# A change to a kernel

A Trainium2 kernel in raw Bass. Each change is traced through the code before it is run; then its result is given, and at the end why.

## The inputs

From the reference program:

~~~python
kernel_name = 'mk_decoder_postln_d2_seqx_r8_3d9e60'
~~~

The reference program's inputs, by name, type and shape:

~~~text
x: float32 [4, 256, 256]
ctx_2048: float32 [4, 256, 256]
L0_attn_Wq: float32 [256, 2048]
L0_attn_Wk: float32 [256, 2048]
L0_attn_Wv: float32 [256, 2048]
L0_attn_Wo: float32 [2048, 256]
L0_xattn_decay: float32 [1, 16, 1]
L0_ffn_norm_w: float32 [256]
L0_ffn_gate_w: float32 [32, 256]
L0_ffn_w13: float32 [32, 256, 256]
L0_ffn_w2: float32 [32, 128, 256]
L0_ffn_shared_gate_w: float32 [256, 128]
L0_ffn_shared_up_w: float32 [256, 128]
L0_ffn_shared_down_w: float32 [128, 256]
L1_attn_w_q: float32 [256, 2048]
L1_attn_w_kv: float32 [256, 1024]
L1_attn_w_dense: float32 [2048, 256]
L1_xattn_Wi: float32 [768, 16]
L1_xattn_bi: float32 [16]
L1_xattn_Wf: float32 [768, 16]
L1_xattn_bf: float32 [16]
L1_xattn_ln_scale: float32 [256]
L1_ffn_gate_weight: float32 [64, 256]
L1_ffn_inv_mapping: int32 [8, 8]
L1_ffn_mask_up_W: float32 [8, 256, 8]
L1_ffn_gate_W: float32 [8, 176, 256]
L1_ffn_gate_qa: float32 [8, 8, 8, 256]
L1_ffn_gate_qb: float32 [8, 8, 176, 8]
L1_ffn_gate_scale: float32 [8, 176]
L1_ffn_up_W: float32 [8, 176, 256]
L1_ffn_up_qa: float32 [8, 8, 8, 256]
L1_ffn_up_qb: float32 [8, 8, 176, 8]
L1_ffn_up_scale: float32 [8, 176]
L1_ffn_down_W: float32 [8, 256, 176]
L1_ffn_down_qa: float32 [8, 8, 8, 176]
L1_ffn_down_qb: float32 [8, 8, 256, 8]
L1_ffn_down_scale: float32 [8, 256]
L1_ffn_sh_gate_W: float32 [352, 256]
L1_ffn_sh_up_W: float32 [352, 256]
L1_ffn_sh_down_W: float32 [256, 352]
~~~

## The kernel

This version passes the check below. Parts that the changes do not touch are left out, as marked.

~~~python
from contextlib import ExitStack
import concourse.bass as bass
from concourse import mybir
import numpy as np
P = 128
B, S, D = 4, 256, 256
T = B * S
NT = T // P
DC = D // P
QT = S // P
HALF = T // 2
H, HD = 16, 128
CAUSAL = P + S
# ... lines 14 to 22 left out
AX = mybir.AxisListType.X
def at_least(eng, sem, count):
    if isinstance(count, int) and count <= 0:
        return
    eng.wait_ge(sem, count)
class Shared:
    pass
class Memory:
# ... lines 31 to 33 left out
    def sb(self, name, shape, dt=F32):
        return self.stack.enter_context(self.nc.sbuf_tensor(name, shape, dt))
    def ps(self, name, shape, dt=F32):
        return self.stack.enter_context(self.nc.psum_tensor(name, shape, dt))
    def sem(self, name):
        if not self.sems:
            self.stack.callback(self.clear)
        self.sems.append(self.nc.alloc_semaphore(name=name))
# ... lines 42 to 46 left out
def product(pe, out, left, right, start=True, stop=True):
    pe.matmul(out, left[0], right[1], start=start, stop=False)
    pe.matmul(out, left[0], right[0], start=False, stop=False)
    return pe.matmul(out, left[1], right[0], start=False, stop=stop)
# ... lines 51 to 55 left out
class NormState:
# ... lines 57 to 75 left out
    def squares(self, act, tile):
        act.wait_ge(self.centred, tile + 1)
        at_least(act, self.squared, tile - 1)
        act.activation(self.sq[:, tile % 2, :], self.t[:, tile, :], ACT.Square, bias=self.nmean[:, tile:tile + 1],
                       accum_out=self.ssq[:, tile:tile + 1]).then_inc(self.squared, 1)
# ... lines 81 to 87 left out
    def apply(self, dve, tile):
        dve.wait_ge(self.rstd_done, tile + 1)
        dve.tensor_scalar(self.k.x[:, tile, :], self.t[:, tile, :], self.nmean[:, tile:tile + 1],
                          self.rstd[:, tile:tile + 1], ALU.add, ALU.mult).then_inc(self.normed, 1)
class WideNormState(NormState):
    LEAST, UNIT, MOST = 1e-15, 2.0 ** -64, 1e9
    def __init__(self, m, k, tag):
# ... lines 95 to 105 left out
        self.step = m.sem(f"{tag}_step")
        self.steps = 0
    def mean(self, dve, tile, eps=LN_EPS):
        one = slice(tile, tile + 1)
# ... lines 110 to 117 left out
        dve.tensor_scalar(self.scaled[:, one], self.amax[:, one], self.LEAST, None, ALU.max).then_inc(self.peaked_, 1)
# ... lines 119 to 121 left out
        dve.reciprocal(self.inv[:, one], self.scaled[:, one]).then_inc(self.inverted, 1)
# ... lines 123 to 127 left out
    def squares(self, act, tile):
        act.wait_ge(self.inverted, tile + 1)
        at_least(act, self.squared, tile - 1)
        act.activation(self.sq[:, tile % 2, :], self.t[:, tile, :], ACT.Square, scale=self.inv[:, tile:tile + 1],
                       accum_out=self.ssq[:, tile:tile + 1]).then_inc(self.squared, 1)
    def power(self, pool, tile):
        one = slice(tile, tile + 1)
        def chain(ins):
            self.steps += 1
            ins.then_inc(self.step, 1)
            pool.wait_ge(self.step, self.steps)
# ... lines 139 to 146 left out
    def apply(self, dve, tile):
        dve.wait_ge(self.rstd_done, tile + 1)
        dve.tensor_scalar(self.k.x[:, tile, :], self.t[:, tile, :], self.scaled[:, tile:tile + 1], None, ALU.mult
                          ).then_inc(self.normed, 1)
class Attend:
    PROBS = 4
    TURN, MIX, KEEP = 2, 3, 4
    def __init__(self, m, k, tag, spare):
        self.k = k
        spare = spare[:, 0:6, :].rearrange("p t d -> p (t d)")
        self.probs = spare.rearrange("p (r s) -> p r s", r=self.PROBS)
        self.nmax = m.sb(f"{tag}_nmax", [P, self.PROBS, QT])
        self.total = m.sb(f"{tag}_total", [P, self.PROBS, QT])
        self.rtotal = m.sb(f"{tag}_rtotal", [P, self.PROBS, QT])
        self.probsT = m.sb(f"{tag}_probsT", [P, 2, CAUSAL])
        self.score_ps = m.ps(f"{tag}_score_ps", [P, 2, 512])
        self.turn_ps = m.ps(f"{tag}_turn_ps", [P, 2, 512])
        self.mix_ps = m.ps(f"{tag}_mix_ps", [P, 2, 512])
        self.scored = m.sem(f"{tag}_scored")
        self.maxed = m.sem(f"{tag}_maxed")
        self.exped = m.sem(f"{tag}_exped")
        self.inverted = m.sem(f"{tag}_inverted")
        self.normed = m.sem(f"{tag}_normed")
        self.turned = m.sem(f"{tag}_turned")
        self.turned_kept = m.sem(f"{tag}_turned_kept")
        self.mixed = m.sem(f"{tag}_mixed")
        self.mixed_kept = m.sem(f"{tag}_mixed_kept")
    def scores(self, pe, n, b, q, key):
# ... lines 175 to 181 stand in the diff
                  ).then_inc(self.scored, 1)
    def turn(self, pe, n, b):
        r = b % 2
        pe.wait_ge(self.normed, n + 1)
        at_least(pe, self.turned_kept, n - 1)
        for j in range(3):
            last = pe.transpose(self.turn_ps[:, r, j * P:(j + 1) * P], self.probs[:, b, j * P:(j + 1) * P],
                                self.k.ident[:, :])
        last.then_inc(self.turned, 1)
# ... lines 191 to 197 left out
    def maxima(self, dve, n, b):
        r = b % 2
        dve.wait_ge(self.scored, n + 1)
        at_least(dve, self.exped, n - self.PROBS + 1)
        dve.tensor_reduce(self.nmax[:, b, 0:1], self.score_ps[:, r, 0:P], AX, ALU.max, negate=True)
        dve.tensor_reduce(self.nmax[:, b, 1:2], self.score_ps[:, r, P:P + S], AX, ALU.max, negate=True
                          ).then_inc(self.maxed, 1)
    def exps(self, act, n, b):
        r = b % 2
        act.wait_ge(self.maxed, n + 1)
        at_least(act, self.turned, n - self.PROBS + 1)
        act.activation(self.probs[:, b, 0:P], self.score_ps[:, r, 0:P], ACT.Exp, bias=self.nmax[:, b, 0:1],
                       accum_out=self.total[:, b, 0:1])
        act.activation(self.probs[:, b, P:P + S], self.score_ps[:, r, P:P + S], ACT.Exp, bias=self.nmax[:, b, 1:2],
                       accum_out=self.total[:, b, 1:2]).then_inc(self.exped, 1)
    def divide(self, dve, n, b):
        dve.wait_ge(self.exped, n + 1)
        dve.reciprocal(self.rtotal[:, b, :], self.total[:, b, :]).then_inc(self.inverted, 1)
# ... lines 216 to 219 left out
    def keep_turned(self, act, n, b):
        act.wait_ge(self.turned, n + 1)
        at_least(act, self.mixed, n - 1)
        act.activation(self.probsT[:, b % 2, :], self.turn_ps[:, b % 2, 0:CAUSAL], ACT.Copy).then_inc(self.turned_kept, 1)
    def mixed_out(self, b, head):
        return self.k.ctxT[:, bass.ds(head, 1), b * S:(b + 1) * S].rearrange("p a s -> p (a s)")
    def keep_mixed_act(self, act, n, b, head):
        act.wait_ge(self.mixed, n + 1)
        act.activation(self.mixed_out(b, head), self.mix_ps[:, b % 2, 0:S], ACT.Copy).then_inc(self.mixed_kept, 1)
# ... lines 229 to 234 stand in the diff
        ROT = 4
        w = m.sb("a0_w", [P, 2, 3, DC, HD])
        w_p = Parts(m, "a0_w", [P, 2, 2, DC, HD])
        x_h, x_l = m.sb("a0_x_h", [P, DC, T], F32R), m.sb("a0_x_l", [P, DC, T], F32R)
        qk = m.sb("a0_qk", [P, 2, 2, T])
        v = m.sb("a0_v", [P, 2, NT, HD])
# ... lines 241 to 244 left out
        at = Attend(m, k, "a0", k.y)
        squared = m.sem("a0_squared")
        x_high, x_low = m.sem("a0_x_high"), m.sem("a0_x_low")
        w_high, w_low = m.sem("a0_w_high"), m.sem("a0_w_low")
# ... lines 249 to 268 left out
        with nc.Block() as block:
# ... lines 270 to 283 left out
            def _(pe):
                def project(h, pair, par, c):
# ... lines 286 to 288 left out
                    else:
                        pe.wait_ge(w_low, 2 * h + PIECE[what] + 1)
                    if isinstance(h, int) and h == 0:
                        pe.wait_ge(x_low, DC * (half + 1))
# ... lines 293 to 382 left out
            def _(pool):
# ... lines 384 to 395 left out
                def cut_low(h, par):
                    for piece in range(2):
                        pool.wait_ge(w_high, 2 * h + piece + 1)
                        pool.tensor_tensor(w_p.l[:, par, piece], w[:, par, piece], w_p.h[:, par, piece], ALU.subtract
                                           ).then_inc(w_low, 1)
# ... lines 401 to 413 left out
            def _(act):
# ... lines 415 to 419 left out
                def cut_high(h, pair, par):
                    act.wait_ge(w_in[par], 48 * (pair + 1))
                    at_least(act, v_proj, 2 * (h - 1))
                    for piece in range(2):
                        act.activation(w_p.h[:, par, piece], w[:, par, piece], ACT.Copy).then_inc(w_high, 1)
# ... lines 425 to 435 left out
                rows = SLOTS // P // ZERO_DMAS
# ... lines 437 to 462 left out
SLOTS = E0 * CAP
ZERO_DMAS = 4
# ... lines 465 to 477 left out
        nmax, total, rtotal = (m.sb(f"r_{n}", [P, NT]) for n in ("nmax", "total", "rtotal"))
# ... lines 479 to 484 left out
        mask = m.sb("r_mask", [P, NT, E0], BF16)
# ... lines 486 to 496 left out
        step = m.sem("r_step")
        centred = m.sem("r_centred")
        scored = m.sem("r_scored")
# ... lines 500 to 744 left out
def layer0_experts(nc, k, I):
    RING = 4
    with ExitStack() as stack:
        m = Memory(nc, stack)
        rows = m.sb("e_rows", [P, RING, 2, D])
# ... lines 750 to 762 left out
        w_high, w_low = m.sem("e_w_high"), m.sem("e_w_low")
        stored = k.stored
        turned = m.sem("e_turned")
# ... lines 766 to 771 left out
        with nc.Block() as block:
# ... lines 773 to 812 left out
            def _(pool):
                def cut_low(e, r):
                    pool.wait_ge(w_high, e + 1)
                    pool.tensor_tensor(w13_p.l[:, r], w13[:, r], w13_p.h[:, r], ALU.subtract).then_inc(w_low, 1)
# ... lines 817 to 867 left out
            def _(act):
                def keep_rows(e, r):
                    act.wait_ge(turned, e + 1)
                    at_least(act, up_done, e - 1)
                    act.activation(rowsT.h[:, r % 2, :], turn_ps[:, r % 2, :], ACT.Copy).then_inc(rowsT_high, 1)
                def cut_high(e, r, rnd):
                    act.wait_ge(w_in[r], 16 * (rnd + 1))
                    at_least(act, up_done, e - RING + 1)
                    act.activation(w13_p.h[:, r], w13[:, r], ACT.Copy).then_inc(w_high, 1)
# ... lines 877 to 915 left out
def norm_tail(block, k, ln, turn_ps, turned, extra_pe=None, pe_after=None, act_after=None, act_first=None):
# ... lines 917 to 919 left out
    def _(act):
        if act_first:
            act_first(act)
        for t in range(NT + LAG + 1):
# ... lines 924 to 926 left out
            if u >= 0:
                act.wait_ge(turned, u + 1)
                act.activation(k.xT[:, :, u * P:(u + 1) * P],
                               turn_ps[:, u % 2, 0:D].rearrange("p (c s) -> p c s", c=DC), ACT.Copy
                               ).then_inc(k.xT_ready, 1)
# ... lines 932 to 936 left out
    def _(pe):
        if extra_pe:
            extra_pe(pe)
        for t in range(NT):
            pe.wait_ge(ln.normed, t + 1)
            if t >= 2:
                pe.wait_ge(k.xT_ready, base + t - 1)
            for c in range(DC):
                last = pe.transpose(turn_ps[:, t % 2, c * P:(c + 1) * P], k.x[:, t, c * P:(c + 1) * P], k.ident[:, :])
            last.then_inc(turned, 1)
            if pe_after and t:
                pe.wait_ge(k.xT_ready, base + t)
                pe_after(pe, t - 1)
        if pe_after:
            pe.wait_ge(k.xT_ready, base + NT)
# ... lines 952 to 955 left out
def layer1_prefetch(act, k, I):
    act.dma_start(k.w_kv[:, :, :], I["L1_attn_w_kv"].rearrange("(c p) e -> p c e", p=P)).then_inc(k.kv_in, 16)
# ... lines 958 to 963 left out
def layer1_attention(nc, k, I):
    UNITS = B * H
    STEPS = 2 * H
    with ExitStack() as stack:
        m = Memory(nc, stack)
# ... lines 969 to 978 stand in the diff
        w_high, w_low = m.sem("a1_w_high"), m.sem("a1_w_low")
        x_low = m.sem("a1_x_low")
# ... lines 981 to 1002 stand in the diff
                for step in range(STEPS):
                    at_least(sp, w_low, step - 1)
                    head = step % H
                    sp.dma_start(w[:, step % 2], I["L1_attn_w_q"][:, head * HD:(head + 1) * HD
                                                                  ].rearrange("(c p) d -> p c d", p=P)
                                 ).then_inc(w_in[step % 2], 16)
                    if step == 6:
                        layer1_loads(sp, k, I)
                    if step == 20:
                        sp.wait_ge(job_kept, number["k", 7] + 1)
                        sp.dma_start(k.spread_w, I["spread"]).then_inc(k.spread_in, 16)
                sp.wait_ge(at.turned, UNITS)
# ... lines 1015 to 1017 left out
            def _(pool):
# ... lines 1019 to 1023 left out
                def cut_low(step):
                    pool.wait_ge(w_high, step + 1)
                    pool.tensor_tensor(w_p.l[:, step % 2], w[:, step % 2], w_p.h[:, step % 2], ALU.subtract
                                       ).then_inc(w_low, 1)
                gather(0)
                gather(1)
                ln.power(pool, 0)
                gather(2)
# ... lines 1032 to 1039 stand in the diff
                gather(5)
                cut_low(3)
                ln.power(pool, 4)
                gather(6)
                cut_low(4)
                cut_low(5)
# ... lines 1046 to 1056 left out
            def _(pe):
                def job(kind, which):
# ... lines 1059 to 1061 left out
                    if kind == "x":
                        pe.wait_ge(ln.normed, which + 1)
                        for c in range(DC):
                            last = pe.transpose(out[:, c * P:(c + 1) * P], k.x[:, which, c * P:(c + 1) * P],
                                                k.ident[:, :])
                    elif kind == "v":
                        pe.wait_ge(k.xT_ready, xT_base + which + 1)
                        if which == 0:
                            pe.wait_ge(k.kv_in, 16)
# ... lines 1071 to 1076 stand in the diff
                        for c in range(DC):
                            last = pe.matmul(out, k.w_kv[:, c, g * HD:(g + 1) * HD],
                                             k.xT[:, c, half * HALF:(half + 1) * HALF], start=c == 0, stop=c == DC - 1)
                    else:
                        half = which // H
                        pe.wait_ge(w_low, which + 1)
                        pe.wait_ge(x_low, 4 * half + 4)
# ... lines 1084 to 1086 left out
                    last.then_inc(job_done, 1)
                def mix(u):
                    step, head, b = of(u)
                    g = head // HPG
                    at.mix(pe, u, u % 4, lambda j: v[:, 2 * b + j, g * HD:(g + 1) * HD])
                for one in first:
# ... lines 1093 to 1103 stand in the diff
                    if u >= at.TURN:
                        at.turn(pe, u - at.TURN, (u - at.TURN) % 4)
                    if u >= at.MIX:
                        mix(u - at.MIX)
                at.turn(pe, UNITS - 2, (UNITS - 2) % 4)
                mix(UNITS - 3)
                at.turn(pe, UNITS - 1, (UNITS - 1) % 4)
# ... lines 1111 to 1113 left out
            def _(dve):
                parts = [0]
                def add(t):
                    dve.wait_ge(fetched[t], TOP0 * 16)
                    for j in range(TOP0 - 1):
                        dve.scalar_tensor_tensor(k.y[:, t, :], got(t, j), k.weight[:, t, j:j + 1], k.y[:, t, :],
                                                 ALU.mult, ALU.add).then_inc(part, 1)
                        parts[0] += 1
                        dve.wait_ge(part, parts[0])
                    dve.scalar_tensor_tensor(ln.t[:, t, :], got(t, TOP0 - 1), k.weight[:, t, TOP0 - 1:TOP0],
# ... lines 1124 to 1145 stand in the diff
                    if u in ADD:
                        add(ADD[u])
                    if u in APPLY:
                        ln.apply(dve, APPLY[u])
                    if u in LOW:
                        low(LOW[u])
                at.divide(dve, UNITS - 1, (UNITS - 1) % 4)
                for u in range(UNITS - at.KEEP, UNITS):
                    step, head, b = of(u)
                    at.keep_mixed(dve, u, b, head)
            @block.scalar
            def _(act):
                def keep(kind, which):
                    i = number[kind, which]
                    from_ = job_ps[:, i % 2, :]
                    act.wait_ge(job_done, i + 1)
                    if kind == "x":
                        cells = slice(which * P, (which + 1) * P)
                        both = from_[:, 0:D].rearrange("p (c s) -> p c s", c=DC)
                        act.activation(k.xT[:, :, cells], both, ACT.Copy).then_inc(k.xT_ready, 1)
# ... lines 1166 to 1199 stand in the diff
                        ln.squares(act, SQUARE[u])
                at.keep_turned(act, UNITS - 2, (UNITS - 2) % 4)
                at.keep_turned(act, UNITS - 1, (UNITS - 1) % 4)
def layer1_project(nc, k, I):
    with ExitStack() as stack:
# ... lines 1205 to 1207 left out
        ln = NormState(m, k, "ln_d")
        projected = m.sem("p1_projected")
        c_high, c_low = m.sem("p1_c_high"), m.sem("p1_c_low")
        turned = m.sem("p1_turned")
        with nc.Block() as block:
# ... lines 1213 to 1227 left out
            def _(dve):
# ... lines 1229 to 1232 left out
                for t in range(NT):
                    dve.wait_ge(projected, t + 1)
                    dve.scalar_tensor_tensor(ln.t[:, t, :], y_ps[:, t % 2, 0:D], 1.0, k.x[:, t, :], ALU.mult,
                                             ALU.add, accum_out=ln.sum[:, t:t + 1]).then_inc(ln.summed, 1)
# ... lines 1237 to 1246 left out
LH, LW = 16, 16
# ... lines 1248 to 1250 left out
ROWS = P // B
GROUP = P // VW
# ... lines 1253 to 1257 left out
def layer1_gates(nc, k, I):
    with ExitStack() as stack:
# ... lines 1260 to 1265 left out
        nM, left, left2 = (m.sb(f"g_{n}", [P, CAUSAL]) for n in ("nM", "left", "left2"))
        parts = m.sb("g_parts", [P, 3, CAUSAL], BF16)
        x_p = Parts(m, "g_x", [P, DC, T])
# ... lines 1269 to 1271 left out
        x_high, x_low = m.sem("g_x_high"), m.sem("g_x_low")
        stacked, kept_a, kept_v = m.sem("g_stacked"), m.sem("g_kept_a"), m.sem("g_kept_v")
        gates = m.sem("g_gates")
        step = m.sem("g_step")
# ... lines 1276 to 1283 left out
        turned = m.sem("g_turned")
        kept = m.sem("g_kept")
        v_zero = m.sem("g_v_zero")
        with nc.Block() as block:
            @block.tensor
            def _(pe):
                pe.wait_ge(k.ctx1_in, k.ctx1_loads)
                pe.wait_ge(k.xT_ready, k.xT_count)
                for ps, w in ((f_ps, k.w_f), (i_ps, k.w_i)):
                    for b in range(B):
                        for c in range(GATE_K):
                            moving = k.xT if c < DC else k.cT
                            last = pe.matmul(ps[b * ROWS:(b + 1) * ROWS, 0:S], w[:, c, :],
                                             moving[:, c % DC, b * S:(b + 1) * S], start=c == 0, stop=c == GATE_K - 1,
                                             tile_position=(0, b * ROWS))
                    last.then_inc(gates, 1)
                for n in range(4 * STACKS):
# ... lines 1301 to 1303 left out
                    if n == 2 * STACKS:
                        pe.wait_ge(x_low, DC)
# ... lines 1306 to 1390 left out
class HeadNorm:
    STEPS = 12
# ... lines 1393 to 1403 left out
        self.step = m.sem("hn_step")
# ... lines 1405 to 1415 left out
    def do(self, dve, b, i):
# ... lines 1417 to 1420 left out
        if i == 0:
            dve.wait_ge(self.raw_kept, GROUPS_B * (b + 1))
            done = dve.scalar_tensor_tensor(self.rnorm[:, :, :], self.raw[:, :, :, LW], -1.0, self.raw[:, :, :, LW],
                                            ALU.mult, ALU.max)
        elif i == 1:
            done = dve.tensor_tensor(self.norm[:, :, :], self.rnorm[:, :, :], k.least[:, :, heads], ALU.max)
# ... lines 1427 to 1458 left out
        k, ln = self.k, self.k.ln_e
# ... lines 1460 to 1465 left out
        self.k, self.banks, self.first = k, banks, first
        self.base = k.xT_count - first
        self.turned = m.sem(f"{tag}_turned")
# ... lines 1469 to 1471 left out
        bank = self.banks[(t - self.first) % len(self.banks)]
# ... lines 1473 to 1477 left out
    def keep(self, act, t):
        k = self.k
        act.wait_ge(self.turned, t - self.first + 1)
        bank = self.banks[(t - self.first) % len(self.banks)]
        act.activation(k.xT[:, :, t * P:(t + 1) * P], bank[:, 0:D].rearrange("p (c s) -> p c s", c=DC), ACT.Copy
                       ).then_inc(k.xT_ready, 1)
EARLY = NT // 2
def layer1_lstm(nc, k, I):
    Z_RING, QK_RING = 2, 4
    DECS = 6
    STRIP = 4 * LW
    with ExitStack() as stack:
        m = Memory(nc, stack)
        hn, ln = k.hn, k.ln_e
        dec = m.sb("l_dec", [P, DECS, CAUSAL])
        C = k.wo1[:, 0:12, :].rearrange("p a d -> p (a d)").rearrange("p (r s) -> p r s", r=2 * GROUP)
# ... lines 1494 to 1505 left out
        exped = m.sem("l_exped")
# ... lines 1507 to 1512 left out
        turned = m.sem("l_turned")
# ... lines 1514 to 1668 left out
SPARE = 8 - TOP1
KR = K1 * R1
SIDE = E1 // 2
# ... lines 1672 to 1675 left out
def layer1_route(nc, k, I):
    with ExitStack() as stack:
        m = Memory(nc, stack)
        hn, ln = k.hn, k.ln_e
# ... lines 1680 to 1687 left out
        nmax, total, rtotal = (m.sb(f"s_{n}", [P, NT]) for n in ("nmax", "total", "rtotal"))
        logit, expo, hit = (m.sb(f"s_{n}", [P, NT, E1]) for n in ("logit", "expo", "hit"))
        scores, rest = (m.sb(f"s_{n}", [P, NT, E1 + SPARE]) for n in ("scores", "rest"))
        score, left = scores[:, :, 0:E1], rest[:, :, 0:E1]
# ... lines 1692 to 1709 left out
        exped = m.sem("s_exped")
# ... lines 1711 to 1725 left out
        step = m.sem("s_step")
# ... lines 1727 to 1735 left out
        with nc.Block() as block:
# ... lines 1737 to 1912 left out
            def _(dve):
# ... lines 1914 to 1973 left out
                def soft_rest(half):
                    for side in range(2):
                        cells = k.softT[side][SIDE:2 * SIDE, halves(half)]
# ... lines 1977 to 2020 left out
GU = 3
AT = GU * P
LOADS1 = 8
class ExpertWeights:
    def __init__(self, m, k, I):
        self.I = I
# ... lines 2027 to 2036 left out
        self.up, self.lora, self.down = (Parts(m, "m_up", [P, 2, DC, AT + P]), Parts(m, "m_lora", [P, 2, AT]),
                                         Parts(m, "m_down", [P, 2, 2, D]))
# ... lines 2039 to 2050 left out
        r, I, w_in = e % 2, self.I, self.w_in[e % 2]
# ... lines 2052 to 2065 left out
    def scale(self, pool, e):
# ... lines 2067 to 2097 left out
    def cut_mu_low(self, pool, e):
# ... lines 2099 to 2101 left out
        pool.tensor_tensor(rest, self.mu_w[2 * SIDE:3 * SIDE, e % 2, :], rest, ALU.subtract).then_inc(self.mu_low, 1)
        pool.wait_ge(self.mu_low, e + 1)
    def cut_up_low(self, pool, e):
        r = e % 2
        pool.wait_ge(self.up_high, e + 1)
        pool.tensor_tensor(self.up.l[:, r], self.up_w[:, r], self.up.h[:, r], ALU.subtract).then_inc(self.up_low, 1)
# ... lines 2108 to 2112 left out
    def cut_dqa_low(self, pool, e):
        r = e % 2
        pool.wait_ge(self.dqa_high, e + 1)
        pool.tensor_tensor(self.dqa.l[:, r], self.dqa_w[:, r], self.dqa.h[:, r], ALU.subtract).then_inc(self.dqa_low, 1)
# ... lines 2117 to 2124 left out
def layer1_experts(nc, k, I):
    with ExitStack() as stack:
        m = Memory(nc, stack)
        ew = k.ew
        up, lora, down, dqa, mu, rep = ew.up, ew.lora, ew.down, ew.dqa, ew.mu, ew.rep
        xe, xe_p = m.sb("m_xe", [P, DC, HALF]), Parts(m, "m_xe", [P, 2, DC, HALF])
        wrep = m.sb("m_wrep", [P, 2, HALF])
        aw, aw_p = m.sb("m_aw", [P, HALF]), Parts(m, "m_aw", [P, HALF])
# ... lines 2133 to 2137 left out
        gu_ps = m.ps("m_gu_ps", [P, GU, 512])
# ... lines 2139 to 2149 left out
        gu_done = m.sem("m_gu_done")
# ... lines 2151 to 2159 left out
        with nc.Block() as block:
# ... lines 2161 to 2175 left out
            def _(pe):
# ... lines 2177 to 2198 left out
                def gate_up(n, j):
                    for c in range(DC):
                        product(pe, gu_ps[:, j, :], up[:, n // 2 % 2, c, j * P:(j + 1) * P], xe_p[:, n % 2, c, :],
                                c == 0, False)
                def gate_up_lora(n):
# ... lines 2204 to 2212 stand in the diff
                    if n % 2 == 0:
                        pe.wait_ge(ew.dqa_low, n // 2 + 1)
                    for c, a in enumerate((act0_p, act1_p)):
                        pe.wait_ge(act_low, 2 * n + c + 1)
                        last = product(pe, xe_ps[:, 0, :], dqa[:, n // 2 % 2, c, :], a[:, n % 2, :], c == 0, c == 1)
# ... lines 2218 to 2251 left out
            def _(act):
# ... lines 2253 to 2258 left out
                def keep_aw(n):
                    act.wait_ge(aw_done, n + 1)
                    act.activation(aw_p.h[:, :], aw[:, :], ACT.Copy).then_inc(aw_high, 1)
                keep_xe(0)
                keep_aw(0)
                ew.cut_mu_high(act, 1)
                keep_xe(1)
                act.wait_ge(cleared, 1)
                for r in range(2):
# ... lines 2268 to 2276 stand in the diff
                    act.activation(act0_p.h[:, n % 2, :], act0[:, :], ACT.Copy).then_inc(act_high, 1)
                    act.wait_ge(act_done, 2 * n + 2)
                    act.activation(act1_p.h[0:KR, n % 2, :], act1[0:KR, :], ACT.Copy).then_inc(act_high, 1)
                    if n + 1 < N:
                        keep_aw(n + 1)
                    act.wait_ge(awd_done, n + 1)
                    act.activation(act1_p.h[KR:P, n % 2, :], act1[KR:P, :], ACT.Copy).then_inc(awd_high, 1)
# ... lines 2284 to 2294 left out
            def _(dve):
# ... lines 2296 to 2309 left out
                def weigh_rest(n):
                    dve.wait_ge(aw_high, n + 1)
                    dve.tensor_tensor(aw_p.l[:, :], aw[:, :], aw_p.h[:, :], ALU.subtract).then_inc(aw_low, 1)
                def add(n, q):
                    t = n % 2 * 4 + q
                    dve.wait_ge(down_done, 2 * n + q // 2 + 1)
                    at_least(dve, added, 4 * (n - 2) + q + 1)
                    dve.scalar_tensor_tensor(k.y[:, t, :], down_ps[:, q // 2, q % 2 * D:(q % 2 + 1) * D], k.scalar[:, t, n // 2:n // 2 + 1],
                                             k.y[:, t, :], ALU.mult, ALU.add).then_inc(added, 1)
                keep_xe(0)
                xe_rest(0)
                weigh(0)
                weigh_rest(0)
                keep_xe(1)
                xe_rest(1)
# ... lines 2325 to 2331 stand in the diff
                    dve.wait_ge(act_high, 2 * n + 1)
                    dve.tensor_tensor(act0_p.l[:, n % 2, :], act0[:, :], act0_p.h[:, n % 2, :], ALU.subtract
                                      ).then_inc(act_low, 1)
                    dve.wait_ge(act_high, 2 * n + 2)
                    dve.tensor_tensor(act1_p.l[0:KR, n % 2, :], act1[0:KR, :], act1_p.h[0:KR, n % 2, :], ALU.subtract
# ... lines 2337 to 2348 left out
                    dve.tensor_tensor(act1_p.l[KR:P, n % 2, :], act1[KR:P, :], act1_p.h[KR:P, n % 2, :],
                                      ALU.subtract).then_inc(awd_low, 1)
# ... lines 2351 to 2355 left out
def layer1_last_norm(nc, k, O):
    with ExitStack() as stack:
        m = Memory(nc, stack)
        ln = NormState(m, k, "ln_f")
        stored = k.y_stored
        y_out = O["y"].rearrange("b (t p) d -> p (b t) d", p=P)
        with nc.Block() as block:
            @block.vector
            def _(dve):
                for t in range(NT):
                    dve.tensor_scalar(ln.t[:, t, :], k.y[:, t, :], 1.0, 0.0, ALU.mult, ALU.add,
                                      accum_out=ln.sum[:, t:t + 1]).then_inc(ln.summed, 1)
# ... lines 2368 to 2449 left out
    after = np.where(np.arange(P)[:, None] > np.arange(P)[None, :], -1e30, 0.0)
# ... lines 2451 to 2453 left out
def layouts1(a):
# ... lines 2455 to 2459 left out
    def gate_bias(v):
        return np.tile(np.concatenate([v, z(ROWS - LH)]), B)[:, None]
# ... lines 2462 to 2468 left out
    lora = np.concatenate([tiles(gqb, np.zeros_like(uqb)), tiles(np.zeros_like(gqb), uqb)], 1)
# ... lines 2470 to 2479 left out
    return {"w_i": gate_rows(a["L1_xattn_Wi"]), "w_f": gate_rows(a["L1_xattn_Wf"]),
            "b_i": gate_bias(a["L1_xattn_bi"]), "b_f": gate_bias(a["L1_xattn_bf"]),
            "head_scale": np.tile(a["L1_xattn_ln_scale"], (P, 1)),
# ... lines 2483 to 2488 left out
def load_inputs(nc, k, I):
    k.x_loads = DC * 16
    first = [(k.cos_q, "cos_q"), (k.sin_q, "sin_q"), (k.cos_k, "cos_k"), (k.sin_k, "sin_k"),
             (k.ident_bf, "ident_bf"), (k.mask_bf, "mask_bf"), (k.ident, "ident")]
    k.n_first = 16 * len(first)
    with nc.Block() as block:
        @block.sync
        def _(sp):
            for c in range(DC):
                sp.dma_start(k.xT[:, c, :], I["xT"][c * P:(c + 1) * P, :]).then_inc(k.x_loaded, 16)
# ... lines 2499 to 2518 left out
def build(nc, I, O):
    with ExitStack() as stack:
# ... lines 2521 to 2523 left out
        k.xT = m.sb("xT", [P, DC, T])
        k.cT = m.sb("cT", [P, DC, T])
        k.ident = m.sb("ident", [P, P])
        k.ident_bf = m.sb("ident_bf", [P, P], BF16)
# ... lines 2528 to 2534 stand in the diff
        k.sh_up = m.sb("sh_up", [P, DC, 2 * I0])
        k.sh_down = m.sb("sh_down", [P, D])
        k.weight = m.sb("weight", [P, NT, TOP0])
        k.to_slot = m.sb("to_slot", [P, NT, TOP0], I32)
        k.from_slot = m.sb("from_slot", [P, NT, TOP0], I32)
        k.slots = nc.dram_tensor("slots", [SLOTS, D], F32, kind="Internal").ap()
        k.out_slots = nc.dram_tensor("out_slots", [SLOTS, D], F32, kind="Internal").ap()
# ... lines 2542 to 2545 left out
        k.xT_ready, k.hT_ready = m.sem("xT_ready"), m.sem("hT_ready")
# ... lines 2547 to 2568 left out
        k.w_kv, k.c_tok, k.wo = k.hT, k.h, k.wo1
# ... lines 2570 to 2580 left out
        k.v1 = mk.sb("v1", [P, NT, KV])
        layer1(nc, k, I, O)
def constants():
    freqs = (1.0 / 10000.0 ** (np.arange(0, HD, 2, dtype=np.float32) / HD)).astype(np.float32)
    ang = np.outer(np.arange(S, dtype=np.float32), freqs)
# ... lines 2586 to 2592 stand in the diff
            "ones_bf": np.ones((P, P), mybir.dt.np(BF16)),
            "iota_e": np.tile(np.arange(E0, dtype=np.float32), (P, 1))}
def layouts(a):
    c = np.ascontiguousarray
    return {"xT": c(a["x"].reshape(T, D).T), "ctxT": c(a["ctx_2048"].reshape(T, D).T),
            "decay": c(np.repeat(a["L0_xattn_decay"].reshape(H), D // H).reshape(DC, P).T),
            "norm_w": np.tile(a["L0_ffn_norm_w"], (P, 1)), "gate_wT": c(a["L0_ffn_gate_w"].T),
# ... lines 2600 to 2615 left out
    arrays, I = {}, {}
# ... lines 2617 to 2619 left out
        I[name] = nc.dram_tensor(f"in_{name}_dram", v.shape, mybir.dt.from_np(v.dtype), kind="ExternalInput").ap()
# ... lines 2621 to 2626 left out
~~~

## The check

Each version is built for the chip and then run in the instruction-level simulator with its race detector on. The run must end, and the outputs must be finite and agree with the reference within bounds. A version can fail by a data race, a semaphore race, a deadlock, NaN or inf, wrong values, a read of memory that it has not written, or a refusal by the build. The simulator fills memory that was never written with NaN and refuses most reads of bytes that still belong to an earlier tile.

## Change 1, to the kernel above

~~~diff
--- before.py
+++ after.py
@@ -175,7 +175,7 @@
         r, k = b % 2, self.k
         at_least(pe, self.exped, n - 1)
         diagonals = self.score_ps[:, r, :].rearrange("p (a s) -> p a s", a=2)[:, :, 0:P]
-        pe.matmul(diagonals, k.ident_bf[:, :], k.mask_bf[:, :].rearrange("p (a s) -> p a s", a=2), start=True,
+        pe.matmul(diagonals, k.ident_bf[:, :], k.mask_bf[:, :].rearrange("p (a s) -> p a s", a=3)[:, ::2, :], start=True,
                   stop=False, skip_group_check=True)
         pe.matmul(self.score_ps[:, r, 0:P], q(0, P), key(0, P), start=False, stop=True, skip_group_check=True)
         pe.matmul(self.score_ps[:, r, P:P + S], q(P, S), key(0, S), start=False, stop=True, skip_group_check=True
@@ -229,6 +229,26 @@
     def keep_mixed(self, dve, n, b, head):
         dve.wait_ge(self.mixed, n + 1)
         dve.tensor_copy(self.mixed_out(b, head), self.mix_ps[:, b % 2, 0:S]).then_inc(self.mixed_kept, 1)
+class MaskedAttend(Attend):
+    def scores(self, pe, n, b, q, key):
+        r = b % 2
+        at_least(pe, self.maxed, n - 1)
+        pe.matmul(self.score_ps[:, r, 0:P], q(0, P), key(0, P), start=True, stop=True)
+        pe.matmul(self.score_ps[:, r, P:P + S], q(P, S), key(0, S), start=True, stop=True).then_inc(self.scored, 1)
+    def maxima(self, dve, n, b):
+        r = b % 2
+        at_least(dve, self.turned, n - self.PROBS + 1)
+        dve.wait_ge(self.scored, n + 1)
+        for i, cells in enumerate((slice(0, P), slice(P, P + S))):
+            done = dve.tensor_tensor_reduce(self.probs[:, b, cells], self.score_ps[:, r, cells], self.k.mask_bf[:, cells],
+                                            -1.0, 3e38, ALU.add, ALU.min, self.nmax[:, b, i:i + 1])
+        done.then_inc(self.maxed, 1)
+    def exps(self, act, n, b):
+        act.wait_ge(self.maxed, n + 1)
+        act.activation(self.probs[:, b, 0:P], self.probs[:, b, 0:P], ACT.Exp, bias=self.nmax[:, b, 0:1], scale=-1.0,
+                       accum_out=self.total[:, b, 0:1])
+        act.activation(self.probs[:, b, P:P + S], self.probs[:, b, P:P + S], ACT.Exp, bias=self.nmax[:, b, 1:2],
+                       scale=-1.0, accum_out=self.total[:, b, 1:2]).then_inc(self.exped, 1)
 def layer0_attention(nc, k, I):
     with ExitStack() as stack:
         m = Memory(nc, stack)
@@ -969,10 +989,10 @@
         kT, v = k.kT1, k.v1
         w = m.sb("a1_w", [P, 2, DC, HD])
         w_p, x_p = Parts(m, "a1_w", [P, 2, DC, HD]), k.c_p
-        q = k.y[:, 0:4, :].rearrange("p t d -> p (t d)").rearrange("p (r s) -> p r s", r=2)
+        q = k.y[:, 0:4, :]
         ln = NormState(m, k, "ln_c", k.x)
         job_ps = m.ps("a1_job_ps", [P, 2, 512])
-        at = Attend(m, k, "a1", k.h)
+        at = MaskedAttend(m, k, "a1", k.h)
         fetched = k.fetched
         part = m.sem("a1_part")
         w_in = [m.sem("a1_w_in0"), m.sem("a1_w_in1")]
@@ -981,22 +1001,33 @@
         job_done, job_kept = m.sem("a1_job_done"), m.sem("a1_job_kept")
         xT_base = k.xT_count
         k.xT_count += NT
-        first = [("x", 0), ("v", 0), ("x", 1), ("v", 1), ("x", 2), ("v", 2), ("x", 3), ("k", 0), ("q", 0), ("v", 3)]
-        later = [("k", 1), ("k", 2), ("k", 3), ("x", 4), ("v", 4), ("x", 5), ("v", 5), ("x", 6), ("v", 6), ("x", 7),
-                 ("v", 7), ("k", 4), ("k", 5), ("k", 6), ("k", 7)]
+        EARLY = 4
+        first = [("x", 0), ("v", 0), ("x", 1), ("v", 1), ("kb", (0, 0)), ("qb", (0, 0)), ("qb", (1, 0))]
+        later = [("x", 4), ("v", 4), ("x", 5), ("v", 5), ("x", 6), ("v", 6), ("x", 7), ("v", 7),
+                 ("k", 4), ("k", 5), ("k", 6), ("k", 7)]
         beside = [[] for _ in range(UNITS)]
-        for u in range(UNITS):
+        beside[0] = [("kb", (1, 0))]
+        beside[1] = [("kb", (2, 0)), ("x", 2), ("v", 2), ("kb", (3, 0)), ("x", 3), ("kb", (0, 1)), ("qb", (0, 1)),
+                     ("qb", (1, 1)), ("v", 3)]
+        beside[3] = [("kb", (1, 1))]
+        beside[5] = [("kb", (2, 1)), ("kb", (3, 1))]
+        for u in range(2, UNITS):
             if u % 2 == 0 and u // 2 + 1 < STEPS:
                 beside[u].append(("q", u // 2 + 1))
-            elif u // 2 < len(later):
-                beside[u].append(later[u // 2])
+            elif u >= 7 and (u - 7) // 2 < len(later):
+                beside[u].append(later[(u - 7) // 2])
         number = {job: i for i, job in enumerate(first + [job for jobs in beside for job in jobs])}
         ADD, SQUARE, APPLY, LOW = ({first_u + 4 * t: 4 + t for t in range(4)} for first_u in (2, 3, 5, 8))
         def got(t, j):
             row = TOP0 * t + j
             return k.ctxT[:, row // 2, HALF + row % 2 * D:HALF + (row % 2 + 1) * D]
         def of(u):
+            if u < EARLY:
+                return u % 2, u % 2, u // 2
             return u // 2, u // 2 % H, u // (2 * H) * 2 + u % 2
+        def q_job(u):
+            step, head, b = of(u)
+            return number["qb", (head, b)] if u < EARLY else number["q", step]
         with nc.Block() as block:
             @block.sync
             def _(sp):
@@ -1032,8 +1063,6 @@
                 ln.power(pool, 1)
                 gather(3)
                 ln.power(pool, 2)
-                cut_low(0)
-                cut_low(1)
                 ln.power(pool, 3)
                 gather(4)
                 cut_low(2)
@@ -1071,6 +1100,19 @@
                         for c in range(DC):
                             last = pe.matmul(out, k.xT[:, c, which * P:(which + 1) * P], k.w_kv[:, c, KV:2 * KV],
                                              start=c == 0, stop=c == DC - 1)
+                    elif kind == "kb":
+                        g, b = which
+                        pe.wait_ge(k.xT_ready, xT_base + 2 * b + 2)
+                        for c in range(DC):
+                            last = pe.matmul(out[:, 0:S], k.w_kv[:, c, g * HD:(g + 1) * HD],
+                                             k.xT[:, c, b * S:(b + 1) * S], start=c == 0, stop=c == DC - 1)
+                    elif kind == "qb":
+                        step, b = which
+                        pe.wait_ge(w_low, step + 1)
+                        pe.wait_ge(x_low, 2 * b + 2)
+                        for c in range(DC):
+                            last = product(pe, out[:, 0:S], w_p[:, step, c, :], x_p[:, c, b * S:(b + 1) * S],
+                                           c == 0, c == DC - 1)
                     elif kind == "k":
                         half, g = divmod(which, GROUPS)
                         pe.wait_ge(k.xT_ready, xT_base + 4 * half + 4)
@@ -1093,11 +1135,9 @@
                     job(*one)
                 for u in range(UNITS):
                     step, head, b = of(u)
-                    if u % 2 == 0:
-                        pe.wait_ge(job_kept, number["q", step] + 1)
-                    if u == 1:
-                        pe.wait_ge(job_kept, number["v", 3] + 1)
-                    at.scores(pe, u, u % 4, lambda i, j: q[:, step % 2, u % 2 * S + i:u % 2 * S + j],
+                    if u < EARLY or u % 2 == 0:
+                        pe.wait_ge(job_kept, q_job(u) + 1)
+                    at.scores(pe, u, u % 4, lambda i, j: q[:, u % 4, i:j],
                               lambda i, j: kT[:, head // HPG, b * S + i:b * S + j])
                     for one in beside[u]:
                         job(*one)
@@ -1124,22 +1164,33 @@
                                              k.y[:, t, :], ALU.mult, ALU.add, accum_out=ln.sum[:, t:t + 1]
                                              ).then_inc(ln.summed, 1)
                     ln.mean(dve, t)
+                def cut_low(step):
+                    dve.wait_ge(w_high, step + 1)
+                    dve.tensor_tensor(w_p.l[:, step], w[:, step], w_p.h[:, step], ALU.subtract).then_inc(w_low, 1)
                 def low(t):
                     cells = slice(t * P, (t + 1) * P)
                     dve.wait_ge(job_kept, number["x", t] + 1)
                     dve.tensor_tensor(x_p.l[:, :, cells], k.xT[:, :, cells], x_p.h[:, :, cells], ALU.subtract
                                       ).then_inc(x_low, 1)
+                cut_low(0)
+                cut_low(1)
                 add(0)
                 ln.apply(dve, 0)
-                for t in range(1, 4):
-                    add(t)
-                    low(t - 1)
-                    ln.apply(dve, t)
-                low(3)
+                add(1)
+                low(0)
+                ln.apply(dve, 1)
+                low(1)
+                add(2)
+                ln.apply(dve, 2)
+                add(3)
                 for u in range(UNITS):
                     at.maxima(dve, u, u % 4)
                     if u:
                         at.divide(dve, u - 1, (u - 1) % 4)
+                    if u == 1:
+                        ln.apply(dve, 3)
+                        low(2)
+                        low(3)
                     if u >= at.KEEP:
                         step, head, b = of(u - at.KEEP)
                         at.keep_mixed(dve, u - at.KEEP, b, head)
@@ -1166,34 +1217,48 @@
                         done = act.activation(x_p.h[:, :, cells], both, ACT.Copy)
                     elif kind == "v":
                         done = act.activation(v[:, which, :], from_, ACT.Copy)
+                    elif kind == "kb":
+                        g, b = which
+                        done = act.activation(kT[:, g, b * S:(b + 1) * S], from_[:, 0:S], ACT.Copy)
+                    elif kind == "qb":
+                        step, b = which
+                        done = act.activation(q[:, 2 * b + step, :], from_[:, 0:S], ACT.Copy, scale=HD ** -0.5)
                     elif kind == "k":
                         half, g = divmod(which, GROUPS)
                         done = act.activation(kT[:, g, half * HALF:(half + 1) * HALF], from_, ACT.Copy)
                     else:
-                        done = act.activation(q[:, which % 2, :], from_, ACT.Copy, scale=HD ** -0.5)
+                        r = 2 * (which % 2)
+                        done = act.activation(q[:, r:r + 2, :].rearrange("p t d -> p (t d)"), from_, ACT.Copy,
+                                              scale=HD ** -0.5)
                     done.then_inc(job_kept, 1)
                 def cut_high(step):
                     act.wait_ge(w_in[step % 2], 16 * (step // 2 + 1))
-                    if step >= 2:
+                    if step in (2, 3):
+                        act.wait_ge(job_done, number["qb", (step - 2, 1)] + 1)
+                    elif step >= 4:
                         act.wait_ge(job_done, number["q", step - 2] + 1)
                     act.activation(w_p.h[:, step % 2], w[:, step % 2], ACT.Copy).then_inc(w_high, 1)
+                cut_high(0)
+                cut_high(1)
                 ln.squares(act, 0)
                 keep("x", 0)
-                for t in range(1, 4):
-                    ln.squares(act, t)
-                    keep("v", t - 1)
-                    if t == 3:
-                        cut_high(0)
-                        cut_high(1)
-                    keep("x", t)
+                ln.squares(act, 1)
+                keep("v", 0)
+                keep("x", 1)
+                keep("v", 1)
+                ln.squares(act, 2)
                 for one in first[-3:]:
                     keep(*one)
                 for u in range(UNITS):
+                    if u == 1:
+                        ln.squares(act, 3)
                     at.exps(act, u, u % 4)
-                    if u % 2 == 0 and u // 2 + 2 < STEPS:
+                    if 2 <= u and u % 2 == 0 and u // 2 + 2 < STEPS:
                         cut_high(u // 2 + 2)
                     for one in beside[u]:
                         keep(*one)
+                        if one == ("qb", (1, 1)):
+                            cut_high(2)
                     if u >= at.TURN:
                         at.keep_turned(act, u - at.TURN, (u - at.TURN) % 4)
                     if u in SQUARE:
@@ -2204,9 +2269,14 @@
                     if n % 2 == 0:
                         pe.wait_ge(ew.lora_low, n // 2 + 1)
                     pe.wait_ge(aw_low, n + 1)
-                    for j in (0, 2, 1):
-                        product(pe, gu_ps[:, j, :], lora[:, n // 2 % 2, j * P:(j + 1) * P], aw_p[:, :], False, True
-                                ).then_inc(gu_done, 1)
+                    e = n // 2 % 2
+                    for left, right in ((lora.h, aw_p.l), (lora.h, aw_p.h), (lora.l, aw_p.h)):
+                        for j in range(2):
+                            rows = slice(j * KR, (j + 1) * KR)
+                            last = pe.matmul(gu_ps[:, j, :], left[rows, e, j * P:(j + 1) * P], right[rows, :],
+                                             start=False, stop=left is lora.l, tile_position=(j * KR, 0))
+                    last.then_inc(gu_done, 1)
+                    product(pe, gu_ps[:, 2, :], lora[:, e, 2 * P:3 * P], aw_p[:, :], False, True).then_inc(gu_done, 1)
                 def down_input(n):
                     if n == 0:
                         pe.wait_ge(clear_h, 2)
@@ -2268,9 +2338,9 @@
                     act.activation(act1_p.h[KR:P, r, :], act1[KR:P, :], ACT.Copy)
                     act.activation(act1_p.l[KR:P, r, :], act1[KR:P, :], ACT.Copy).then_inc(clear_h, 1)
                 for n in range(N):
-                    act.wait_ge(gu_done, GU * n + 1)
+                    act.wait_ge(gu_done, 2 * n + 1)
                     act.activation(silu0[:, :], gu_ps[:, 0, :], ACT.Silu).then_inc(silu_done, 1)
-                    act.wait_ge(gu_done, GU * n + 2)
+                    act.wait_ge(gu_done, 2 * n + 2)
                     act.activation(silu1[0:REST, :], gu_ps[0:REST, 2, :], ACT.Silu)
                     act.activation(up1[0:REST, :], gu_ps[KR:KR + REST, 2, :], ACT.Copy).then_inc(silu_done, 1)
                     act.wait_ge(act_done, 2 * n + 1)
@@ -2325,7 +2395,7 @@
                 dve.wait_ge(cleared, 1)
                 for n in range(N):
                     dve.wait_ge(silu_done, 2 * n + 1)
-                    dve.wait_ge(gu_done, GU * (n + 1))
+                    dve.wait_ge(gu_done, 2 * n + 1)
                     dve.tensor_tensor(act0[:, :], silu0[:, :], gu_ps[:, 1, :], ALU.mult).then_inc(act_done, 1)
                     dve.wait_ge(silu_done, 2 * n + 2)
                     dve.tensor_tensor(act1[0:REST, :], silu1[0:REST, :], up1[0:REST, :], ALU.mult).then_inc(act_done, 1)
@@ -2528,7 +2598,7 @@
         k.before_bf = m.sb("before_bf", [P, P], BF16)
         k.ones_bf = m.sb("ones_bf", [P, P], BF16)
         k.iota_e = m.sb("iota_e", [P, E0])
-        k.mask_bf = m.sb("mask_bf", [P, S], BF16)
+        k.mask_bf = m.sb("mask_bf", [P, CAUSAL], BF16)
         k.decay = m.sb("decay", [P, DC])
         k.norm_w = m.sb("norm_w", [P, D])
         k.gate_w = m.sb("gate_w", [P, DC, E0])
@@ -2586,7 +2656,8 @@
     cos, sin = (np.repeat(f(ang).astype(np.float32).T, 2, 0) for f in (np.cos, np.sin))
     sin[0::2] *= -1.0
     scale = np.float32(1.0 / np.sqrt(HD))
-    mask = np.tile(np.where(np.arange(P)[None, :] > np.arange(P)[:, None], -1e30, 0.0), (1, 2))
+    late = np.where(np.arange(P)[None, :] > np.arange(P)[:, None], -1e30, 0.0)
+    mask = np.concatenate([late, 0 * late, late], 1)
     return {"ident": np.eye(P, dtype=np.float32), "ident_bf": np.eye(P).astype(mybir.dt.np(BF16)),
             "mask_bf": mask.astype(mybir.dt.np(BF16)), "cos_q": cos * scale, "cos_k": cos, "sin_q": sin * scale,
             "sin_k": sin, "before_bf": np.triu(np.ones((P, P)), 1).astype(mybir.dt.np(BF16)),
~~~

### Trace

1. The diff, hunk by hunk.
- Layer 0 `scores`: the mask is viewed as three 128-blocks, taking `::2`.
- New `MaskedAttend`: mask added on the vector engine; touches `score_ps`, `probs`, `nmax`, and waits on `maxed` and `turned`.
- `layer1_attention`: `q` becomes four 256-wide slots in `k.y[:,0:4]`; new jobs `kb`, `qb`; new `beside`, `of`, `q_job`; `cut_low(0)`, `cut_low(1)` move from pool to DVE; `apply(3)`, `squares(3)`, `low(2)`, `low(3)` move to u == 1; `cut_high` gets new waits.
- Experts: lora matmuls for j = 0, 1 use 64-row tiles; `gu_done` counts 2 per n.
- `mask_bf` grows to [P, 384], 256 bytes more per partition; its array is `[late, 0, late]`.

2. Layer 0 mask. 384 columns in three blocks, `::2` gives blocks 0 and 2, both `late`: shape [P, 2, 128]. The output `diagonals` is columns 0:128 and 256:384. The values match the old tiled pair.

3. `MaskedAttend` arithmetic. `probs = (score + mask) * -1`, minimum with 3e38 gives `nmax = -max`. `exps` computes exp(-probs + nmax) = exp(score + mask - max). Columns 0:128 get `late`, 128:256 zero, 256:384 `late`: the second query tile has its diagonal at 256:384. Masked cells give exp(-1e30) = 0. One PSUM input, one bf16 SBUF input, fp32 output into SBUF: legal for VectorE by the Trainium skill's PSUM page.

4. PSUM in `scores`. Both matmuls now have `start=True` in one bank. The second clears the bits of the first, but the data stays and nothing more accumulates, which is the case of the PSUM page ("PSUM — Partial Sum Buffer") for packed groups. Does n overwrite a bank still being read? `at_least(pe, self.maxed, n - 1)` means maxima n-2 is complete; it was the only reader, since `exps` now reads `probs`. Closed.

5. Reuse of `probs`, `nmax`, `total`. At n = 4 DVE waits `turned >= 1`, so turn 0 has read slot 0; turn 0 followed `normed` 1, which followed exps 0. `exps` lost its `turned` wait, but `maxed >= n + 1` carries it. Cycle? turn(0) is issued at PE u = 2 after scores(2), needing divide(0), done at DVE u = 1. No cycle.

6. Who writes `q`? `qb` (step, b) goes to slot 2b + step: (0,0) to 0, (1,0) to 1, (0,1) to 2, (1,1) to 3. `of` gives u = 0: step 0, b 0; u = 1: step 1, b 0; u = 2: step 0, b 1; u = 3: step 1, b 1; read slot u % 4 agrees. For u = 4, 5, job q 2 writes slots 0, 1 with b 0, b 1; q 3 writes slots 2, 3 for u = 6, 7. q 2 is issued after scores(2), q 3 after scores(4), so old reads are done before ACT writes. At u = 62, step 31 uses slots 2, 3 likewise.

7. Does `q` hit `k.y` rows that `add(t)` still needs? Slot t is `k.y[:, t, :]`. Slots 0, 1 are written after job x 1, which waits `normed` 2, after add(1). Slots 2, 3 are written after x 3 (normed 4), after add(3). Later adds use rows 4 to 7. Closed by the job order in `beside[1]`.

8. Keys and values. u = 0, 1 need group 0, b 0: `kb (0,0)`. u = 2, 3 need `kb (0,1)`, before `qb (0,1)` in `beside[1]`. u = 8 starts head 4 (with four heads per group): `kb (1,0)`, `(1,1)` are in `beside[0]` and `beside[3]`, kept before q 4. `kb (2,1)`, `(3,1)` come at 5. Half 1: k 4 to k 7 fall at u = 23, 25, 27, 29, before q 16 at 30. mix(2) at u = 5 needs v 2, v 3: PE saw q 2 kept, a later number.

9. Startup as a chain. ACT: cut_high 0, 1, squares 0, keep x0, squares 1, v0, x1, v1, squares 2, then `first[-3:]` = kb, qb, qb. DVE: cut_low 0, 1, add 0, apply 0, add 1, low 0, apply 1, low 1 (needs x1 kept), add 2, apply 2, add 3. squares 2 needs add 2, which needs keep x1, earlier on ACT. `qb` b 0 waits `x_low` 2, met by low 1. No cycle.

10. u = 1. ACT issues squares 3 before exps 1; add 3 is in DVE's preamble. Pool power 3 then gives `rstd_done` 4. DVE: maxima 1, divide 0, apply 3, low 2, low 3. Low 2 waits x2 kept, whose PE job needs `normed` 3. `qb (0,1)` waits `x_low` 4, from low 3. ACT keeps in the same order. PE scores(2) follows. The chain runs out.

11. Two incrementers of `w_low`. DVE makes 1, 2; pool's cut_low(2) waits `w_high` 3, from cut_high(2), placed after keep `qb (1,1)`, whose PE job waited `w_low` 2. So pool's increment cannot stand in for DVE's. `sp` waits `w_low` 1 before loading step 2 into slot 0; cut_low(0) has read it.

12. `cut_high` reuse. Step 2 waits `qb (0,1)`, last reader of `w_p` slot 0; step 3 waits `qb (1,1)`; step 4 waits q 2, at ACT u = 4. cut_high(2) runs only once, since the regular rule starts at u = 2 with step 3. Closed.

13. Lora. Concatenation puts gate rows over up rows, each zero in the other's columns, so for j = 0 rows 0:KR suffice and for j = 1 rows KR:2KR. With `[KR:P]` in use, KR reads as 64, so `tile_position` is (0,0) and (64,0). Two row tiles run together, but write banks j = 0 and j = 1, avoiding the same-bank collision that page describes. The order h·l, h·h, l·h equals `product`; `stop` falls on `lora.l`.

14. `gu_done`. First increment on the j = 1 matmul; the tensor engine page says matmuls complete in program order, row tiles included, so j = 0 is done. For n = 0: ACT waits 1, DVE 1, then ACT 2; last n likewise 2n+1, 2n+2. No printed wait keeps the GU multiple; left-out waits are not guessed at.

15. Weighing. `mask_bf` is allocated beside `ident`, already read in layer 1. The riskiest new access is `qb` writing `k.y[:, 2:4]`, closed by x 3 preceding it. No fault was found; the remainder is left-out lines and builder behaviour on the new instruction and tile positions. The forecast is a pass.

Verdict before the run: it passes the check (chance of passing: 81 in 100).

### Result

The version failed with a data race.

~~~text
PsumBankConflict: PSUM bank conflict (core 0): DVE READ(a1_mix_ps) and the earlier PE WRITE(a1_mix_ps) both use PSUM bank 6, partitions 0-31, and nothing orders them: the earlier instruction is PE instruction #2054 and engine DVE is only synchronized with PE instructions through #2045.
Prior Instruction I-4291 :  PE Matmult out=[dt.float32@a1_mix_ps_set+128:[[1024, 128], [1, 128]]] in=[dt.float32@a1_probsT_set+256:[[768, 128], [1, 128]], dt.float32@v1_set+1536:[[4096, 128], [1, 128]]] start_tensor_calc=False stop_tensor_calc=True tile_size=(128, 128) tile_position=(0, 0)  update:S[a1_mixed]++1
Current Instruction I-5459 : DVE TensorCopy wait:S[a1_mixed]>=2 out=[dt.float32@attnT1_set+1024:[[16384, 128], [1, 256]]] in=[dt.float32@a1_mix_ps_set:[[1024, 128], [1, 256]]]  update:S[a1_mixed_kept]++1
~~~

## Trying a fix

The DVE copy waits `a1_mixed` >= 2, so it is `keep_mixed` of unit 1, yet it reads `a1_mix_ps` at offset 0. PE #2054 writes offset 128 of the same bank; it belongs to `mix(2)`, and DVE knows PE only through #2045. `mix(u)` passes `u % 4`, so unit 1 fills half 1 and unit 2 half 0. `keep_mixed` picks the half by `b % 2`. The old `of(u)` gave b the parity of u; the new early branch gives `u // 2`, so units 1 and 2 take b 0 and 1 and read each other's half. The output at 1024, head 1 and b 0, is right. The half must follow n while the output follows b. An override in `MaskedAttend` does this and leaves layer 0's calls, which are left out, alone.

~~~diff
--- before.py
+++ after.py
@@ -250,4 +250,7 @@
         act.activation(self.probs[:, b, P:P + S], self.probs[:, b, P:P + S], ACT.Exp, bias=self.nmax[:, b, 1:2],
                        scale=-1.0, accum_out=self.total[:, b, 1:2]).then_inc(self.exped, 1)
+    def keep_mixed(self, dve, n, b, head):
+        dve.wait_ge(self.mixed, n + 1)
+        dve.tensor_copy(self.mixed_out(b, head), self.mix_ps[:, n % 2, 0:S]).then_inc(self.mixed_kept, 1)
 def layer0_attention(nc, k, I):
     with ExitStack() as stack:
~~~

Unit 1 is copied from half 1 and unit 2 from half 0, the halves that `mix` filled; from unit 4 on, n and b agree in parity, so nothing changes there. The counts stay the same: `mix(n + 2)` likely waits for `mixed_kept` of unit n, in the left-out lines. No memory is added. The remaining risk is a fault in a later stage that the first run did not reach, above all the 64-row lora tiles and a left-out wait on `gu_done`. Chance of passing: 82 in 100.

The patched version passed the check.

The run confirms that the half picked by `n % 2` ends the conflict and gives right values; the patched version was not run on a chip. The patch cures the fault, adds no wait and gives up no part of the change. `keep_mixed_act` keeps `b % 2` and would need the same mend if the remapped units used it; the printed layer 1 code does not. That `mix` waits for `mixed_kept` stayed a guess at left-out lines. The body of `mix` is left out too, so the half that it fills is read from its argument `u % 4`: the message shows unit 2 in half 0, and the passing values fit half 1 for unit 1.

## Why change 1 failed

The deciding rule is in the kernel's code: producer and consumer must pick one slot for one unit, and a wait on `mixed` for unit n covers the writes of `mix` up to unit n, but not those of `mix(n + 1)`, which goes to the other slot. Before the change, equal parities of unit and batch protected these lines. On a chip the PSUM page of the Trainium skill gives an error and mostly wrong data for an overlapping write and read of a bank; without overlap, unit 1 could still store another unit's result.

The trace in hindsight. Step 6 stopped early. It ran the new `of` by hand, with "u = 1: step 1, b 0; u = 2: step 0, b 1", and compared it only with the `q` slots. Step 8 visited mix(2) for its values, but not for its output slot. No step visited `keep_mixed`, which takes the b of `of`.

It was assumed, unchecked, that every other user of b still had the parity of u. In `keep_mixed` b is a batch; in `scores`, `turn` and `exps` it is `u % 4`. Putting u = 1 through `at.mix(pe, u, u % 4, ...)` and `at.keep_mixed(dve, u - at.KEEP, b, head)` gives slots 1 and 0.

Step 15's forecast of a pass was therefore wrong, and so was its claim that only left-out lines and builder behaviour remained: the fault stands in printed lines. The slot and unit numbers of steps 6 and 12 recount correctly.

To carry over. When a change reorders how a unit number maps to batch or head, run the new mapping through every caller that takes a returned value, and compare the buffer slot that the producer writes with the slot that the consumer reads, for each unit that is remapped.
